# A change to a kernel

A Trainium2 kernel in raw Bass. Each change is traced through the code before it is run; then its result is given, and at the end why.

## The inputs

From the reference program:

~~~python
kernel_name = 'mk_gps_d2_gnn_r16_1bb50b'
~~~

The reference program's inputs, by name, type and shape:

~~~text
x: float32 [3125, 256]
src: int32 [100000]
dst: int32 [100000]
L0_gnn_W: float32 [256, 256]
L0_gnn_att_src: float32 [4, 64]
L0_gnn_att_dst: float32 [4, 64]
L0_gnn_bias: float32 [256]
L0_mix_ln1_g: float32 [256]
L0_mix_ln1_b: float32 [256]
L0_mix_Wx: float32 [256, 256]
L0_mix_bx: float32 [256]
L0_mix_Wq: float32 [32, 4]
L0_mix_Wk: float32 [32, 4]
L0_mix_Wv: float32 [32, 32]
L0_mix_Wo: float32 [256, 256]
L0_mix_bo: float32 [256]
L0_mix_ln2_g: float32 [256]
L0_mix_ln2_b: float32 [256]
L0_mix_W1: float32 [256, 1024]
L0_mix_b1: float32 [1024]
L0_mix_W2: float32 [1024, 256]
L0_mix_b2: float32 [256]
L0_ffn_Wr: float32 [256, 8]
L0_ffn_br: float32 [8]
L0_ffn_ln_g: float32 [8, 256]
L0_ffn_ln_b: float32 [8, 256]
L0_ffn_W1: float32 [8, 256, 1024]
L0_ffn_b1: float32 [8, 1024]
L0_ffn_W2: float32 [8, 1024, 256]
L0_ffn_b2: float32 [8, 256]
L1_gnn_W1: float32 [256, 512]
L1_gnn_a_src1: float32 [4, 128]
L1_gnn_a_dst1: float32 [4, 128]
L1_gnn_b1: float32 [512]
L1_gnn_W2: float32 [512, 512]
L1_gnn_a_src2: float32 [4, 128]
L1_gnn_a_dst2: float32 [4, 128]
L1_gnn_b2: float32 [512]
L1_gnn_W3: float32 [512, 256]
L1_gnn_a_src3: float32 [1, 256]
L1_gnn_a_dst3: float32 [1, 256]
L1_gnn_b3: float32 [256]
L1_gnn_M1: float32 [256, 256]
L1_gnn_mb1: float32 [256]
L1_gnn_M2: float32 [256, 128]
L1_gnn_mb2: float32 [128]
L1_gnn_M3: float32 [128, 256]
L1_gnn_mb3: float32 [256]
L1_mix_w_qkv: float32 [1536, 256]
L1_mix_w_out: float32 [256, 512]
L1_mix_b_out: float32 [256]
L1_ffn_sW1: float32 [256, 256]
L1_ffn_sb1: float32 [256]
L1_ffn_sW2: float32 [256, 128]
L1_ffn_sb2: float32 [128]
L1_ffn_sW3: float32 [128, 256]
L1_ffn_sb3: float32 [256]
L1_ffn_eW1: float32 [4, 256, 128]
L1_ffn_eb1: float32 [4, 128]
L1_ffn_eW2: float32 [4, 128, 64]
L1_ffn_eb2: float32 [4, 64]
L1_ffn_eW3: float32 [4, 64, 256]
L1_ffn_eb3: float32 [4, 256]
L1_ffn_gW: float32 [256, 4]
L1_ffn_gb: float32 [4]
~~~

## The kernel

This version passes the check below. Parts that the changes do not touch are left out, as marked.

~~~python
from contextlib import ExitStack
import concourse.bass as bass
from concourse import mybir
ALU = mybir.AluOpType
ACT = mybir.ActivationFunctionType
AX_X = mybir.AxisListType.X
F32 = mybir.dt.float32
BF16 = mybir.dt.bfloat16
I32 = mybir.dt.int32
ds = bass.ds
N = 3125
R = 125
T = N // R
U = 5
D = 256
# ... lines 16 to 22 stand in the diff
    return i * RING3.count(RING3[k]) + RING3[:k].count(RING3[k])
class Stage:
    def __init__(self, nc, name):
        self.nc, self.name, self.ctx, self.sems = nc, name, ExitStack(), []
    def __enter__(self):
        self.tick = self.sem("tick")
        return self
    def sb(self, name, shape, dt=F32):
        return self.ctx.enter_context(self.nc.sbuf_tensor(f"{self.name}_{name}", shape, dt))
    def ps(self, name, banks):
        return self.ctx.enter_context(self.nc.psum_tensor(f"{self.name}_{name}", [P, banks, 512], F32))
    def sem(self, name):
        h = self.nc.alloc_semaphore(f"{self.name}_{name}")
        self.sems.append(h)
        return h
# ... lines 38 to 47 left out
def wait_apart(eng, tick, sem, value):
    eng.wait_ge(sem, value)
    eng.sem_inc(tick, 1)
# ... lines 51 to 68 left out
def stage_edge_codes(nc, m, X, x_rows, x_in, sums):
    HB = EP // 8
    with Stage(nc, "codes") as s:
# ... lines 72 to 85 left out
        hot, counted, summed, prefix = s.sem("hot"), s.sem("counted"), s.sem("summed"), s.sem("prefix")
# ... lines 87 to 116 left out
        def _(dve):
# ... lines 118 to 125 left out
            nc.vector.scalar_tensor_tensor(out=edge[:], in0=dstf[:], scalar=float(N), in1=srcf[:], op0=ALU.mult, op1=ALU.add).then_inc(joined, 1)
# ... lines 127 to 132 left out
            with dve.Fori(0, 4) as i:
                for par in range(2):
# ... lines 135 to 138 left out
                    last.then_inc(hot, 1)
# ... lines 140 to 142 left out
            dve.wait_ge(counted, 8)
# ... lines 144 to 154 left out
        def _(pe):
            pe.sem_inc(spent, 2)
            with pe.Fori(0, 4) as i:
                for par in range(2):
                    pe.wait_ge(hot, i * 2 + par + 1)
# ... lines 160 to 162 left out
                    last.then_inc(counted, 1)
# ... lines 164 to 172 left out
class Prepared:
    def __init__(self, W1, ROWS, H, F, W):
        flat, self.H, self.F, self.W = W1.rearrange("p a n -> p (a n)"), H, F, W
        HF, SC = H * F, 2 * H
# ... lines 177 to 185 left out
    def fold(self, nc):
        HF, SC = self.H * self.F, 2 * self.H
# ... lines 188 to 193 left out
def stage_keys(nc, m, a, K, own, ownw, steps, X, sums, pre):
    G, W, HF = NW // R, pre.W, pre.H * pre.F
    with Stage(nc, "keys") as s:
# ... lines 197 to 207 left out
        off, offw, fives = s.sb("off", [P, R]), s.sb("offw", [P, R]), s.sb("fives", [P, T])
# ... lines 209 to 212 left out
        def _(sp):
# ... lines 214 to 217 left out
            sp.dma_start(pre.wg[:, :, 0:HF], a["L0_gnn_W"].rearrange("(c p) n -> p c n", p=P)).then_inc(gat_in, 16)
            for x, v in enumerate((a["L0_gnn_att_src"], a["L0_gnn_att_dst"])):
                sp.dma_start(pre.att[:, x, :], v.rearrange("h f -> (h f)").partition_broadcast(P)).then_inc(gat_in, 16)
            sp.dma_start(pre.bt, a["L0_gnn_bias"].partition_broadcast(R)).then_inc(gat_in, 16)
# ... lines 222 to 230 left out
        def _(dve):
# ... lines 232 to 255 left out
            nc.vector.tensor_copy(pre.spread[:, 2:4, :], bx[:].unsqueeze(2).to_broadcast([P, 2, R])).then_inc(spread_ready, 1)
# ... lines 257 to 273 left out
            flat = "p g e -> p (g e)"
# ... lines 275 to 279 left out
            nc.vector.tensor_reduce(cnt[:], inside[:].rearrange(flat), AX_X, ALU.add).then_inc(summed, 1)
# ... lines 281 to 283 left out
        def _(pe):
# ... lines 285 to 290 left out
            for k in range(2):
                nc.tensor.matmul(pss[0:R, 0, 0:W], pre.spread[:, 2 + k, :], pre.wb[:, k, :], start=(k == 0), stop=False)
            pe.wait_ge(copied_plain, 1)
            for x in range(2):
                last = nc.tensor.matmul(pss[0:R, 0, 0:W], pre.spread[:, x, :], pre.plain[:, x, :], start=False, stop=(x == 1))
# ... lines 296 to 303 left out
            nc.tensor.matmul(pss[0:1, 0, 0:1], cnt[:], m.ones[0:R, 0:1], start=True, stop=True).then_inc(total, 1)
        @block.scalar
        def _(act):
            act.wait_ge(joined, 1)
            for x in range(2):
                last = nc.scalar.activation(pre.plain[:, x, :], psj[:, x, 0:W], ACT.Copy)
            last.then_inc(copied_plain, 1)
            sums.root(act)
            for g in range(G):
# ... lines 313 to 332 stand in the diff
                for c in range(2):
                    for oh, c0 in ((ohq, 0), (ohb, 2)):
# ... lines 335 to 344 stand in the diff
                pe.wait_ge(hot, t + 1)
                for j, windows in JOBS:
                    w0, nw = windows[0], len(windows)
                    if t > 0:
                        pe.wait_ge(free, (t - 1) * 7 + j + 1)
                    nc.tensor.matmul(ps[0:R, j, 0:nw * R], own[:, t, :], ownw[:, w0:w0 + nw, :].rearrange("p w b -> p (w b)"), start=True, stop=False)
                    for x, w in enumerate(windows):
                        for c in range(2):
                            last = nc.tensor.matmul(ps[0:R, j, x * R:(x + 1) * R], ohq[:, t % 2, c, w // 2, :, w % 2], ohb[:, t % 2, c, w // 2, :, w % 2],
                                                    start=False, stop=(x == nw - 1 and c == 1))
# ... lines 355 to 363 stand in the diff
                for j, windows in JOBS:
# ... lines 365 to 373 stand in the diff
                sp.wait_ge(nl_ready, t + 1)
                tile_dma(sp, m.NLQ[:, t], nl[:, t % 2], nl_out[t % 2])
def await_counts(sp, nl_out):
    for n, x in enumerate(nl_out):
        sp.wait_ge(x, 32 * len(range(n, T, 2)))
def stage_counts_general(nc, m, wstart_rows, nl_out):
    BLOCKS = (EDGES + CAP - 1) // CAP
    with Stage(nc, "general") as s:
        wstart = s.sb("wstart", [P, NW])
# ... lines 383 to 394 stand in the diff
            with eng.If(eng.value_load(m.flag[0:1, 0:1], min_val=0, max_val=1)):
# ... lines 396 to 403 stand in the diff
            nc.vector.scalar_tensor_tensor(out=off[:], in0=m.pcol[0:R, 0:1], scalar=1.0 / QW, in1=off[:], op0=ALU.mult, op1=ALU.subtract)
            nc.vector.tensor_tensor(offw[:], m.iota[0:R, 0:R], offw[:], ALU.subtract)
            nc.vector.drain()
            for op in (ALU.add, ALU.subtract):
                nc.vector.tensor_scalar(off[:], off[:], ROUND, None, op)
                nc.vector.drain()
            nc.vector.tensor_scalar(own[:], m.iota[0:R, 0:T], off[:, 0:1], None, ALU.is_equal)
            for w in range(T):
                nc.vector.tensor_scalar(ownw[:, w, :], offw[:], float(W5 * w), None, ALU.is_equal)
            nc.vector.drain()
            with dve.Fori(0, T) as t:
                dve.wait_ge(out, t * 32 + 32)
                nc.vector.memset(nl[:], 0.0).then_inc(zeroed, 1)
                with dve.Fori(0, BLOCKS) as r:
                    dve.wait_ge(loaded, t * (16 * BLOCKS) + r * 16 + 16)
                    nc.vector.tensor_tensor(relq[:], e[:, :, 0].unsqueeze(1).to_broadcast([P, T, 2]),
                                            wstart[:, ds(t * T, T)].unsqueeze(2).to_broadcast([P, T, 2]), ALU.subtract)
# ... lines 421 to 425 left out
                    last.then_inc(hot, 1)
                    dve.wait_ge(full, t * BLOCKS + r + 1)
                    for j, windows in JOBS:
                        nw = len(windows)
                        view = nl[:, 4 * j:4 * j + nw, :].rearrange("p w b -> p (w b)")
                        last = nc.vector.tensor_tensor(view, view, ps[0:R, j, 0:nw * R], ALU.add)
                    last.then_inc(added, 1)
                nc.vector.drain()
# ... lines 434 to 447 stand in the diff
                    pe.wait_ge(hot, t * BLOCKS + r + 1)
                    for j, windows in JOBS:
                        for x, w in enumerate(windows):
                            for c in range(2):
                                last = nc.tensor.matmul(ps[0:R, j, x * R:(x + 1) * R], ohq[:, w, c], ohb[:, c], start=(c == 0), stop=(c == 1))
                    last.then_inc(full, 1)
        def sp_part(sp):
            await_counts(sp, nl_out)
            sp.dma_start(wstart[:], wstart_rows).then_inc(starts_in, 16)
            sp.sem_inc(out, 32)
            sp.sem_inc(added, 1)
            with sp.Fori(0, T) as t:
                with sp.Fori(0, BLOCKS) as r:
                    wait_apart(sp, s.tick, added, t * BLOCKS + r + 1)
# ... lines 462 to 468 stand in the diff
        def _(sp):
            either(sp, sp_part)
        @block.vector
        def _(dve):
            either(dve, dve_part)
        @block.scalar
        def _(act):
            either(act, act_part)
# ... lines 477 to 479 left out
class Stats:
# ... lines 481 to 485 left out
    def take(self, t, row):
        self.nc.vector.bn_stats(self.st[:, t, :], row)
# ... lines 488 to 509 left out
    def root(self, act):
        for n in range(1 if self.again is None else 2):
            act.wait_ge(self.var_ready, n + 1)
            self.nc.scalar.activation(self.std[:], self.var[:], ACT.Sqrt, bias=self.eps[:, 0:1]).then_inc(self.std_ready, 1)
# ... lines 514 to 529 left out
def stage_norm(nc, m, name, rows, mean, rstd, outT, out_rows=None, affine=None):
    with Stage(nc, name) as s:
        xn = s.sb("xn", [R, U, D])
        ps = s.ps("ps", U)
        normed, turned, free = s.sem("normed"), s.sem("turned"), s.sem("free")
# ... lines 535 to 539 left out
        def _(dve):
            with dve.Fori(0, T // U) as i:
                for k in range(U):
# ... lines 543 to 546 left out
                    nc.vector.tensor_scalar(xn[:, k, :], cols(rows[:, ds(t, 1), :]), mean[:, ds(t, 1)], rstd[:, ds(t, 1)],
                                            ALU.subtract, ALU.mult).then_inc(normed, 1)
        @block.tensor
        def _(pe):
            pe.sem_inc(turned, U)
            with pe.Fori(0, T // U) as i:
                for k in range(U):
                    t = i * U + k
                    pe.wait_ge(normed, t + 1)
                    pe.wait_ge(free, t + 1)
# ... lines 557 to 560 left out
        def _(act):
            act.sem_inc(free, U)
# ... lines 563 to 565 left out
            with act.Fori(0, T // U) as i:
                for k in range(U):
# ... lines 568 to 571 left out
                    else:
                        for c in range(2):
                            last = nc.scalar.activation(outT[:, c, ds(t * R, R)], ps[:, k, c * R:(c + 1) * R], ACT.Identity,
                                                        bias=gb[:, 2 + c:3 + c], scale=gb[:, c:c + 1])
                    last.then_inc(free, 1)
        if out_rows is not None:
            @block.gpsimd
            def _(pool):
                pool.sem_inc(kept, U)
                with pool.Fori(0, T // U) as i:
                    for k in range(U):
                        t = i * U + k
                        pool.wait_ge(normed, t + 1)
                        nc.gpsimd.tensor_copy(cols(out_rows[:, ds(t, 1), :]), xn[:, k, :]).then_inc(kept, 1)
CHUNKS, STRIDE = 8, 390
WIDE = N - (CHUNKS - 1) * STRIDE
def stage_linear(nc, name, xT, KC, w, bias, MC, func, outT):
    with Stage(nc, name) as s:
        wt, bt = s.sb("w", [P, KC, MC * P]), s.sb("b", [P, MC])
        ps = s.ps("ps", 2 * MC)
        loaded, full, free = s.sem("loaded"), s.sem("full"), s.sem("free")
        block = s.block()
        @block.sync
        def _(sp):
            sp.dma_start(wt[:], w.rearrange("(c p) n -> p c n", p=P)).then_inc(loaded, 16)
            sp.dma_start(bt[:], bias).then_inc(loaded, 16)
        @block.tensor
        def _(pe):
            pe.wait_ge(loaded, 32)
            with pe.Fori(0, CHUNKS // 2) as i:
                for par in range(2):
                    for o in range(MC):
                        pe.wait_ge(free, (i * 2 + par) * MC + o + 1)
# ... lines 605 to 607 left out
                        last.then_inc(full, 1)
        @block.scalar
        def _(act):
            act.sem_inc(free, 2 * MC)
            act.wait_ge(loaded, 32)
            with act.Fori(0, CHUNKS // 2) as i:
                for par in range(2):
                    for o in range(MC):
                        nc.scalar.drain()
                        act.wait_ge(full, (i * 2 + par) * MC + o + 1)
                        nc.scalar.activation(outT[:, o, ds((i * 2 + par) * STRIDE, WIDE)], ps[:, par * MC + o, 0:WIDE], func,
                                             bias=bt[:, o:o + 1]).then_inc(free, 1)
class RowProducts:
# ... lines 621 to 625 left out
        self.ps = s.ps("ps", 3 * len(outs))
        self.staged, self.full = s.sem("staged"), s.sem("full")
        self.free = [s.sem(f"free{n}") for n in range(readers)]
# ... lines 629 to 632 left out
    def stage(self, pool):
        nc = self.nc
        with pool.Fori(0, T // U) as i:
            for k in range(U):
# ... lines 637 to 639 left out
                for xT, chunks in self.sources:
                    K = xT.shape[0]
# ... lines 642 to 644 left out
    def multiply(self, pe):
        nc = self.nc
        pe.sem_inc(self.full, U)
        if self.setup is not None:
            self.setup(pe)
        with pe.Fori(0, T // U) as i:
            for k in range(U):
                t = i * U + k
                pe.wait_ge(self.staged, t + 1)
                for free in self.free:
                    pe.wait_ge(free, t + 1)
# ... lines 656 to 659 left out
                last.then_inc(self.full, 1)
    def read(self, eng, body, reader=0):
        eng.sem_inc(self.free[reader], 2)
        with eng.Fori(0, T // U) as i:
            for k in range(U):
                eng.wait_ge(self.full, i * U + k + 1 + U)
                body(i, k, i * U + k).then_inc(self.free[reader], 1)
def stage_gat_project(nc, m, g, feed, KC, w, att_s, att_d, bias, AL, HX, kept=None, ahead=None, folds=None):
    H, F, HF = g.heads, g.feat, g.heads * g.feat
    PARTS = max(HF // 256, 1)
    HP, WP = H // PARTS, HF // PARTS
    SC = 2 * H // PARTS
    from_rows = feed.shape[0] == N
    with Stage(nc, g.name + "p") as s:
# ... lines 674 to 680 left out
        ps = s.ps("ps", 3 * PARTS)
        loaded, folded, bias_in = s.sem("loaded"), s.sem("folded"), s.sem("bias_in")
        parts = KC if folds is not None else KC + 2
        staged, full, h_free, al_free = [s.sem(x) for x in ("staged", "full", "h_free", "al_free")]
# ... lines 685 to 688 left out
        def banks(k):
            return ps[0:R, RING3[k] * PARTS:(RING3[k] + 1) * PARTS, :]
        def weights(eng):
            for c in range(KC):
                eng.dma_start(wt[:, c, :, 0:WP], w[c * P:(c + 1) * P].rearrange("p (x n) -> p x n", x=PARTS)).then_inc(loaded, 16)
        @block.sync
        def _(sp):
            if folds is None:
# ... lines 697 to 699 left out
                sp.dma_start(bt[:], bias.partition_broadcast(R)).then_inc(bias_in, 16)
            if from_rows:
                for k in range(U):
                    tile_dma(sp, rows[:, k, :], feed[k * R:(k + 1) * R], rows_in[k])
                with sp.Fori(0, T // U - 1) as i:
                    for k in range(U):
                        wait_apart(sp, s.tick, turned, i * U + k + 1)
# ... lines 707 to 712 left out
        def _(pool):
            nc.gpsimd.memset(HX[:, :, :, F:F + 1], 1.0)
            if not from_rows:
                with pool.Fori(0, T // U) as i:
                    for k in range(U):
                        t = i * U + k
                        pool.wait_ge(full, t + 1)
                        nc.gpsimd.tensor_copy(xs[:, k], feed[:, :, ds(t * R, R)]).then_inc(staged, 1)
        @block.tensor
        def _(pe):
            pe.sem_inc(full, U)
# ... lines 724 to 732 left out
            def multiply(i, k):
# ... lines 734 to 736 left out
                pe.wait_ge(al_free, t + 1)
# ... lines 738 to 740 left out
                last.then_inc(full, 1)
# ... lines 742 to 760 left out
        def _(dve):
            if folds is not None:
                nc.vector.tensor_copy(wt[:, :, :, WP:WP + SC], folds.rearrange("p c (x n) -> p c x n", x=PARTS)).then_inc(folded, 1)
            else:
                dve.wait_ge(loaded, 16 * parts)
                for c in range(KC):
                    for j in range(2):
                        nc.vector.tensor_tensor(prod[:, j, :].rearrange("p (x n) -> p x n", x=PARTS), wt[:, c, :, 0:WP],
                                                att[:, j, :].rearrange("p (x n) -> p x n", x=PARTS), ALU.mult)
                    nc.vector.drain()
                    last = nc.vector.tensor_reduce(wt[:, c, :, WP:WP + SC], prod[:].rearrange("p j (h f) -> p (j h) f", h=H), AX_X, ALU.add)
                    if c < KC - 1:
                        nc.vector.drain()
                last.then_inc(folded, 1)
            dve.wait_ge(bias_in, 16)
            dve.sem_inc(al_free, 2)
            with dve.Fori(0, T // U) as i:
                for k in range(U):
                    t = i * U + k
                    wait_apart(dve, s.tick, full, t + 1 + U)
# ... lines 781 to 788 stand in the diff
            if folds is not None:
                weights(act)
                act.dma_start(bt[:], bias.partition_broadcast(R)).then_inc(bias_in, 16)
            if from_rows:
                with act.Fori(0, T // U) as i:
                    for k in range(U):
                        act.wait_ge(full, i * U + k + 1)
                        act.wait_ge(turned, i * U + k + 1)
                        nc.scalar.activation(xs[:, k].rearrange("p c n -> p (c n)"), pst[:, k % 2, 0:KC * R], ACT.Copy).then_inc(staged, 1)
GROUPS = [(0, 9, 3, 3), (9, 8, 2, 4), (17, 8, 2, 4)]
NG = len(GROUPS)
TURN = 6
def stage_gat_attend(nc, m, g, AL, HX, OUT, X=None, spare=None):
    H, F, HG = g.heads, g.feat, min(g.heads, 2)
    PASSES, UT, BODY = H // HG, HG * T, HG * TURN
    LOOPED = 4 if HG == 2 else 3
    W = HG * F
    with Stage(nc, g.name + "a") as s:
        als, nl = s.sb("als", [R, H, N]), s.sb("nl", [R, 2, N])
        as2 = s.sb("as2", [R, HG, N])[:] if spare is None else spare.rearrange("p (h n) -> p h n", h=HG)
        x = s.sb("x", [R, 3, N])
# ... lines 810 to 826 left out
        def spread_bank(h, c):
            banks, per = GROUPS[c][2:]
# ... lines 829 to 869 left out
        def _(sp):
            def counts(gt, p):
                t = gt - gt // T * T if isinstance(gt, int) else gt
                tile_dma(sp, nl[:, p, :], m.NL[ds(t * R, R)], nl_in[p])
            counts(0, 0)
            counts(1, 1)
            for q in range(PASSES):
                with sp.Fori(0, T // 2 - 1) as i:
                    for p in range(2):
                        wait_apart(sp, s.tick, masked, (q * T + i * 2 + p + 1) * HG)
                        counts(i * 2 + p + 2, (q + p) % 2)
                for t in range(T - 3, T):
                    if q * T + t + 2 < PASSES * T and (t == T - 3 or q < PASSES - 1):
                        sp.wait_ge(masked, (q * T + t + 1) * HG)
                        counts(q * T + t + 2, (q + t) % 2)
        @block.vector
        def _(dve):
            def score(q, i, k):
                b, j, t = ring(q, k), k % HG, i * TURN + k // HG
# ... lines 889 to 899 stand in the diff
                if q == 0:
                    dve.wait_ge(als_ready, (k + 1) * NG)
                    nc.vector.tensor_scalar(as2[:, k, :], als[:, k, :], 0.2, None, ALU.mult)
                    nc.vector.drain()
                else:
                    dve.wait_ge(scaled, (q - 1) * HG + k % HG + 1)
                score(q, 0, k)
            def invert(q, i, k):
                p = (q + k // HG) % 2
                dve.wait_ge(copied, (tile_of(q, i, k) + 1) * HG + 2)
                nc.vector.reciprocal(rec[:, p, :], raw[:, p, :, F]).then_inc(inverted, 1)
            dve.wait_ge(offset_ready, 1)
            for k in range(2):
                if k < HG:
# ... lines 914 to 917 left out
            def step(q, i, k):
                if exists(q, i, k, 2):
                    nq, ni, nk = ahead(q, i, k, 2)
                    if nq > q and nk < HG:
# ... lines 922 to 932 left out
        def _(act):
            def scale(q):
                act.wait_ge(als_ready, H * NG)
                for j in range(HG):
                    nc.scalar.activation(as2[:, j, :], als[:, q * HG + j, :], ACT.Copy, scale=0.2).then_inc(scaled, 1)
            def exponential(q, i, k, c):
# ... lines 939 to 941 left out
                nc.scalar.activation(x[:, b, c0:c1], x[:, b, c0:c1], ACT.Exp, bias=top[:, b:b + 1], scale=-1.0).then_inc(exped, 1)
            def weights(q, i, k, c):
                gi = unit(q, i, k) * NG + c
                a0, n, banks, per = GROUPS[c]
# ... lines 946 to 948 left out
                nc.scalar.activation(wt[:, side, 0:n * R].rearrange("p (b n) -> p b n", b=banks),
                                     pst[0:R, 3 * side:3 * side + banks, 0:per * R], ACT.Copy).then_inc(weighted, 1)
            def rows(q, i, k):
# ... lines 952 to 955 left out
                nc.scalar.activation(raw[:, (q + k // HG) % 2, k % HG, :], pso[0:R, unit(q, 0, k) % 2, 0:F + 1], ACT.Copy).then_inc(copied, 1)
# ... lines 957 to 961 left out
            for h in range(H):
                for c in range(NG):
                    act.wait_ge(spread, h * NG + c + 1)
                    nc.scalar.activation(spread_cols(als[:, h, :], c), spread_bank(h, c), ACT.Copy).then_inc(als_ready, 1)
# ... lines 966 to 990 left out
        def _(pool):
            nc.gpsimd.tensor_scalar(cd[:], AL[:, H:2 * H, :], 0.8, None, ALU.mult).then_inc(offset_ready, 1)
            def rows(q, i, p, gp):
# ... lines 994 to 996 left out
                if g.out == "elu" and not (q == 0 and isinstance(i, int) and i == 0):
                    wait_apart(pool, s.tick, y_out[gp], (i + (q * T + p) // 2) * 32)
                nc.gpsimd.tensor_tensor(yt.rearrange("p (h f) -> p h f", h=HG), raw[:, gp, :, 0:F],
                                        rec[:, gp, :].unsqueeze(2).to_broadcast([R, HG, F]), ALU.mult).then_inc(rows_free, 1)
                nc.gpsimd.drain()
                if g.out == "elu":
                    nc.gpsimd.tensor_scalar(low[:, gp, :], yt, 0.0, -3e38, ALU.min, ALU.max).then_inc(low_ready, 1)
# ... lines 1004 to 1030 left out
        def _(pe):
# ... lines 1032 to 1034 left out
            def turn(q, i, k, c):
                gi = unit(q, i, k) * NG + c
                a0, n, banks, per = GROUPS[c]
# ... lines 1038 to 1079 left out
def graph_attention(nc, m, g, AL, HX, OUT, X=None, spare=None):
# ... lines 1081 to 1205 left out
class SmallProduct:
    def __init__(self, nc, s, m, q, K, rows, X, banks=None):
        self.nc, self.m, self.q, self.K, self.rows, self.X = nc, m, q, K, rows, X
# ... lines 1209 to 1212 left out
        self.moved, self.full, self.free = s.sem("q_moved"), s.sem("sum_full"), s.sem("sum_free")
# ... lines 1214 to 1216 left out
    def ones(self, pool):
        pool.memset(self.qT[:], 1.0).then_inc(self.ones_set, 1)
    def multiply(self, pe):
        nc, K = self.nc, self.K
# ... lines 1221 to 1247 left out
    def add(self, dve, tiles=range(T)):
# ... lines 1249 to 1281 left out
            ps = s.ps("ps", 6)
# ... lines 1283 to 1367 left out
def stage_norm_logits(nc, m, name, rows, mean, rstd, outT, w, b, E, PR, kept=None):
    RINGS = 4
    with Stage(nc, name) as s:
        wt, bt = s.sb("w", [P, 2, E]), s.sb("b", [R, E])
        xn = s.sb("xn", [R, RINGS, D]) if kept is None else None
        ps, psl = s.ps("ps", RINGS), s.ps("psl", 1)
        loaded, normed, turned, copied, full = [s.sem(n) for n in ("loaded", "normed", "turned", "copied", "full")]
        block = s.block()
        def row(t):
# ... lines 1377 to 1382 left out
        def _(dve):
            for t in range(T):
                if kept is None and t >= RINGS:
                    dve.wait_ge(turned, t - RINGS + 1)
                nc.vector.tensor_scalar(row(t), rows[:, t, :], mean[:, t:t + 1], rstd[:, t:t + 1], ALU.subtract, ALU.mult).then_inc(normed, 1)
            dve.wait_ge(loaded, 32)
            dve.wait_ge(full, 1)
            nc.vector.tensor_tensor(PR, psl[0:R, 0, 0:T * E].rearrange("p (t e) -> p t e", t=T), bt[:].unsqueeze(1).to_broadcast([R, T, E]), ALU.add)
        @block.tensor
        def _(pe):
# ... lines 1393 to 1411 left out
            last.then_inc(full, 1)
        @block.scalar
        def _(act):
            for t in range(T):
                act.wait_ge(turned, t + 1)
                nc.scalar.activation(outT[:, :, t * R:(t + 1) * R], ps[:, t % RINGS, 0:2 * R].rearrange("p (c n) -> p c n", c=2), ACT.Copy).then_inc(copied, 1)
class GateMath:
# ... lines 1419 to 1427 left out
    def compute(self, dve):
        nc, PR, E, GATE, PICK = self.nc, self.PR, self.E, self.GATE, self.PICK
        wide = [R, T, E]
        drain = nc.vector.drain
# ... lines 1432 to 1441 left out
        nc.vector.tensor_tensor(PR, PR, self.spread(self.red[:]), ALU.subtract).then_inc(self.step, 1)
# ... lines 1443 to 1462 left out
        if self.second_softmax:
            nc.vector.tensor_reduce(self.red[:], PR, AX_X, ALU.max)
            drain()
            nc.vector.tensor_tensor(PR, PR, self.spread(self.red[:]), ALU.subtract).then_inc(self.step, 1)
# ... lines 1467 to 1485 left out
def stage_front(nc, m, g, X, nl_out, mean, rstd, again, XN, AL, HX, MIX, pre):
    H, F = g.heads, g.feat
    HF, SC, W = H * F, 2 * H, MIX.shape[2] - 1
    XS, RINGS = 4, 3
    with Stage(nc, "front") as s:
        s.sems.extend(nl_out)
# ... lines 1492 to 1494 left out
        normed, turned, copied, full, mix_out, gat_out, score_out = [s.sem(n) for n in ("normed", "turned", "copied", "full", "mix_out", "gat_out", "score_out")]
        block = s.block()
        @block.sync
        def _(sp):
            await_counts(sp, nl_out)
# ... lines 1500 to 1504 left out
        def _(dve):
            def norm(t):
                nc.vector.tensor_scalar(XN[:, t, :], X[:, t, :], mean[:, t:t + 1], rstd[:, t:t + 1], ALU.subtract, ALU.mult).then_inc(normed, 1)
            for t in range(XS):
                norm(t)
            for t in range(T):
                if t + XS < T:
                    norm(t + XS)
                dve.wait_ge(full, t + 1)
                nc.vector.scalar_tensor_tensor(out=MIX[:, t, 0:W], in0=psm[0:R, t % RINGS, 0:W], scalar=again[:, t:t + 1], in1=bm,
                                               op0=ALU.mult, op1=ALU.add).then_inc(mix_out, 1)
# ... lines 1516 to 1522 stand in the diff
                pe.wait_ge(normed, t + 1)
                if t > 1:
                    pe.wait_ge(copied, t - 1)
                for c in range(2):
                    last = nc.tensor.transpose(pst[:, t % 2, c * R:(c + 1) * R], XN[:, t, c * P:(c + 1) * P], m.ident[0:R, 0:R])
                last.then_inc(turned, 1)
            def products(t):
                pe.wait_ge(copied, t + 1)
                if t >= RINGS:
                    for out in (mix_out, gat_out, score_out):
                        pe.wait_ge(out, t - RINGS + 1)
                for to, right, n in ((psm, wm, W), (psg, wg, HF + SC)):
                    for c in range(2):
                        last = nc.tensor.matmul(to[0:R, t % RINGS, 0:n], xs[:, t % XS, c, :], right[:, c, :], start=(c == 0), stop=(c == 1))
                last.then_inc(full, 1)
# ... lines 1538 to 1544 left out
        def _(act):
            for t in range(T):
                act.wait_ge(turned, t + 1)
                if t >= XS:
                    act.wait_ge(full, t - XS + 1)
                nc.scalar.activation(xs[:, t % XS].rearrange("p c n -> p (c n)"), pst[:, t % 2, 0:2 * R], ACT.Copy).then_inc(copied, 1)
# ... lines 1551 to 1553 left out
def stage_dense_product(nc, m, a, w1, w2, w_in, ROWS_, mean, rstd, X, layers):
    MH, JOBS_, GROUPS_, XR = 8, 16, T // U, U + 1
    with Stage(nc, "mlp") as s:
# ... lines 1557 to 1578 left out
        def _(dve):
# ... lines 1580 to 1588 left out
            def norm(j):
                for k in range(U):
# ... lines 1591 to 1593 left out
                    nc.vector.tensor_scalar(xn[:, t % XR, :], ROWS_[:, t, :], mean[:, t:t + 1], rstd[:, t:t + 1], ALU.subtract, ALU.mult).then_inc(normed, 1)
# ... lines 1595 to 1658 left out
        def _(act):
            act.wait_ge(small_in, 48)
            for j in range(GROUPS_):
                for k in range(U):
                    t = j * U + k
                    act.wait_ge(turned, t + 1)
                    for c in range(2):
                        last = nc.scalar.activation(xT[:, j % 2, c, k * R:(k + 1) * R], pst[:, t % 2, c * R:(c + 1) * R], ACT.Identity,
                                                    bias=gb[:, 2 + c:3 + c], scale=gb[:, c:c + 1])
# ... lines 1668 to 1680 left out
def stage_route(nc, m, XN, AGAIN, GATE, PICK, TOKEN, PLACE, WGT, EID):
    E = 8
    with Stage(nc, "route") as s:
# ... lines 1684 to 1690 left out
        ps, psi = s.ps("ps", 2), s.ps("psi", 1)
        counted, normed, placed, listed, rows_out = [s.sem(x) for x in ("counted", "normed", "placed", "listed", "rows_out")]
        block = s.block()
        flat, byexpert = "p e t -> p (e t)", "p e t -> p t e"
# ... lines 1695 to 1953 left out
def stage_linear_attention(nc, m, a, xT, WEFF, vectors, X):
# ... lines 1955 to 1957 left out
    with ExitStack() as cc:
        DOTS = cc.enter_context(nc.sbuf_tensor("lin_DOTS", [P, PAIRS, P], F32))[:]
        with Stage(nc, "lina") as s:
# ... lines 1961 to 1964 left out
            ps, psd = s.ps("ps", 6), s.ps("psd", 1)
            rows, rows_in = s.sb("rows", [R, 2, D]), s.sem("rows_in")
            loaded, centred, full, free, v_free, squared, var_ready, std_ready, k_ready, v_ready, dotted = [
# ... lines 1968 to 2001 left out
            def _(dve):
# ... lines 2003 to 2013 left out
                def scale(t):
# ... lines 2015 to 2054 left out
        with Stage(nc, "linb") as s:
            wq, wo = s.sb("wq", [P, PAIRS, D]), s.sb("wo", [P, PAIRS, D])
            mo = s.sb("mo", [P, PAIRS, D])
            ps, psw = s.ps("ps", PAIRS), s.ps("psw", 2)
            loaded, full, moved, done = s.sem("loaded"), s.sem("full"), s.sem("moved"), s.sem("done")
# ... lines 2060 to 2115 left out
def stage_last_ffn(nc, m, a, xT, PR, X, OUT, GB):
    E, PAIRS_ = 4, 2
    with Stage(nc, "ffn") as s:
# ... lines 2119 to 2144 left out
        PARTS = 2 + PAIRS_
# ... lines 2146 to 2233 left out
        def _(act):
            def evacuate(j, n):
# ... lines 2236 to 2243 left out
                nc.scalar.activation(to, psh[:, job % 4, 0:c1 - c0], ACT.Relu, bias=bias).then_inc(h_ready, 1)
            gm.exponential(act, 0)
            act.wait_ge(w_in, 16 * (E + 3))
            for n in range(JOBS_):
# ... lines 2248 to 2253 left out
                if FIRST_TURN <= n < FIRST_TURN + len(FOURS):
# ... lines 2255 to 2257 left out
                    nc.scalar.activation(gT[0:E, FOURS[g][0] * R:FOURS[g][0] * R + w], pst[0:E, 0, 0:w], ACT.Copy).then_inc(gate_moved, 1)
# ... lines 2259 to 2285 left out
def build(nc, a, out):
# ... lines 2287 to 2298 left out
    with ExitStack() as ctx:
        def sb(name, shape, dt=F32, c=ctx):
            return c.enter_context(nc.sbuf_tensor(name, shape, dt))
# ... lines 2302 to 2308 left out
        m.ident, m.iota, m.below, m.ones = take(P), take(P), take(P), take(P)
# ... lines 2310 to 2313 left out
        AL, ROWS = sb("AL", [R, 2 * 4, T])[:], sb("HX", [P, T * 4 * (P + 1)])[:]
        def rows_of(g):
            return ROWS[0:R, 0:T * g.heads * (g.feat + 1)].rearrange("p (t h f) -> p t h f", t=T, h=g.heads)
        with ExitStack() as cx:
# ... lines 2318 to 2322 left out
                block = s.block()
                @block.sync
                def _(sp):
                    sp.dma_start(C[:], a["consts"]).then_inc(loaded, 16)
                    sp.wait_ge(loaded, 16)
            g0 = Gat("g0", 4, 64, "relu")
            with ExitStack() as c1:
                XN, AGAIN = sb("XN0", [R, T, D], F32, c1)[:], sb("AGAIN0", [R, T], F32, c1)[:]
# ... lines 2331 to 2337 stand in the diff
                    c.enter_context(first.ctx)
                    sums = Stats(nc, first, MEAN, RSTD, AGAIN)
                    sums.sems = first.sems
                    stage_edge_codes(nc, m, X, x_rows, x_in, sums)
# ... lines 2342 to 2348 stand in the diff
                with ExitStack() as c2:
                    MIX = sb("MIX", [R, T, 2 * 32 + D + 1], F32, c2)[:]
                    stage_front(nc, m, g0, X, nl_out, MEAN, RSTD, AGAIN, XN, AL, rows_of(g0), MIX, pre)
                    stage_mix(nc, m, a, MIX, XN, MEAN, RSTD, ahead, mlp_in)
                stage_dense_product(nc, m, a, W1, W2, mlp_in, XN, MEAN, RSTD, X,
                                    [(a[f"L1_gnn_W{n}"], a[f"L1_gnn_a_src{n}"], a[f"L1_gnn_a_dst{n}"], WA[n]) for n in (1, 2, 3)])
            graph_attention(nc, m, g0, AL, rows_of(g0), None, X, ROWS[0:R, T * 4 * 65:T * 4 * 65 + 2 * N])
            with ExitStack() as c:
                GATE, PICK = sb("GATE0", [R, 8, T], F32, c)[:], sb("PICK", [R, 8, T], F32, c)[:]
                TOKEN, PLACE, WGT = sb("TOKEN", [P, NT], I32, c)[:], sb("PLACE", [P, NT], I32, c)[:], sb("WGT", [P, NT], F32, c)[:]
                EID, AGAIN = sb("EID", [1, NT], I32, c)[:], sb("AGAIN", [R, T], F32, c)[:]
# ... lines 2360 to 2363 left out
                with ExitStack() as c1:
                    XN, XT = sb("XN1", [R, T, D], F32, c1)[:], sb("XT1", [P, 2, N], F32, c1)[:]
                    stage_stats(nc, "st3", X, MEAN, RSTD, None, AGAIN)
                    PR = sb("PR0", [R, T, 8], F32, c1)[:]
                    stage_norm_logits(nc, m, "nm3", X, MEAN, RSTD, XT, a["L0_ffn_Wr"], a["L0_ffn_br"], 8, PR, XN)
# ... lines 2369 to 2372 left out
            with ExitStack() as c:
                XT, WEFF = sb("XT2", [P, 2, N], F32, c)[:], sb("WEFF", [P, 2, D], F32, c)[:]
# ... lines 2375 to 2382 left out
        with ExitStack() as c:
# ... lines 2384 to 2391 left out
            XT, PR = sb("XT3", [P, 2, N], F32, c)[:], sb("PR1", [R, T, 4], F32, c)[:]
# ... lines 2393 to 2437 left out
~~~

## The check

Each version is built for the chip and then run in the instruction-level simulator with its race detector on. The run must end, and the outputs must be finite and agree with the reference within bounds. A version can fail by a data race, a semaphore race, a deadlock, NaN or inf, wrong values, a read of memory that it has not written, or a refusal by the build. The simulator fills memory that was never written with NaN and refuses most reads of bytes that still belong to an earlier tile.

## Change 1, to the kernel above

~~~diff
--- before.py
+++ after.py
@@ -16,7 +16,6 @@
 P = 128
 CUT = 112
 EPS = 1e-5
-NEG = 1e30
 ROUND = 12582912.0
 RING3 = [0, 1, 0, 1, 2]
 def uses(i, k):
@@ -313,20 +312,15 @@
                 act.wait_ge(turned, g + 1)
                 nc.scalar.activation(K[:, :, g * W5:(g + 1) * W5, 0:T], pst[:, g, 0:4 * R].rearrange("p (j t w) -> p j t w", j=4, t=W5), ACT.Copy)
 JOBS = [(j, range(4 * j, min(4 * j + 4, T))) for j in range(7)]
-TINY = 2.0 ** -60
-def stage_counts(nc, m, K, own, ownw, steps, nl, ln, nl_out, pre):
+def stage_counts(nc, m, K, own, ownw, steps, nl, nl_out, pre):
     with Stage(nc, "counts") as s:
         ohb, ohq = s.sb("ohb", [P, 2, 2, PAIRS, R, 2], BF16), s.sb("ohq", [P, 2, 2, PAIRS, QW, 2], BF16)
         ps = s.ps("ps", 7)
-        neg = s.sb("neg", [R, 2])
-        hot, full, free, both_ready, nl_ready = s.sem("hot"), s.sem("full"), s.sem("free"), s.sem("both_ready"), s.sem("nl_ready")
+        hot, full, free, nl_ready = s.sem("hot"), s.sem("full"), s.sem("free"), s.sem("nl_ready")
         block = s.block()
         @block.vector
         def _(dve):
             numbers = steps.unsqueeze(1).to_broadcast([P, PAIRS, R, 2])
-            def lowered(t):
-                dve.wait_ge(both_ready, t + 1)
-                nc.vector.tensor_tensor(nl[:, t % 2], nl[:, t % 2], ln[:, t % 2], ALU.subtract).then_inc(nl_ready, 1)
             for t in range(T):
                 if t > 1:
                     dve.wait_ge(full, (t - 1) * 7)
@@ -335,10 +329,7 @@
                         code = K[:, c0 + c, t, :].rearrange("p (x y) -> p x y", y=2).unsqueeze(2).to_broadcast([P, PAIRS, R, 2])
                         last = nc.vector.tensor_tensor(oh[:, t % 2, c], code, numbers, ALU.is_equal)
                 last.then_inc(hot, 1)
-                if t > 0:
-                    lowered(t - 1)
             pre.fold(nc)
-            lowered(T - 1)
         @block.tensor
         def _(pe):
             for t in range(T):
@@ -355,9 +346,6 @@
                     last.then_inc(full, 1)
         @block.scalar
         def _(act):
-            nc.scalar.activation(neg[:, 0:1], m.ones[0:R, 0:1], ACT.Copy, scale=NEG)
-            nc.scalar.activation(neg[:, 1:2], m.ones[0:R, 0:1], ACT.Copy, scale=TINY)
-            nc.scalar.drain()
             for t in range(T):
                 if t > 1:
                     act.wait_ge(nl_out[t % 2], (t // 2) * 32)
@@ -365,9 +353,8 @@
                     act.wait_ge(full, t * 7 + j + 1)
                     w0, nw = windows[0], len(windows)
                     counted = ps[0:R, j, 0:nw * R].rearrange("p (w b) -> p w b", b=R)
-                    nc.scalar.activation(ln[:, t % 2, w0:w0 + nw, :], counted, ACT.Ln, bias=neg[:, 1:2])
-                    nc.scalar.activation(nl[:, t % 2, w0:w0 + nw, :], counted, ACT.Relu, bias=neg[:, 0:1], scale=-NEG).then_inc(free, 1)
-                nc.scalar.drain().then_inc(both_ready, 1)
+                    nc.scalar.activation(nl[:, t % 2, w0:w0 + nw, :], counted, ACT.Ln).then_inc(free, 1)
+                nc.scalar.drain().then_inc(nl_ready, 1)
         @block.sync
         def _(sp):
             for t in range(T):
@@ -383,12 +370,12 @@
         e = s.sb("e", [P, 2, 2])
         relq = s.sb("relq", [P, T, 2])
         ohb, ohq = s.sb("ohb", [P, 2, R], BF16), s.sb("ohq", [P, T, 2, QW], BF16)
-        nl, ln = s.sb("nl", [R, T, R]), s.sb("ln", [R, T, R])
-        off, offw, ownw, neg = s.sb("off", [R, 1]), s.sb("offw", [R, R]), s.sb("ownw", [R, T, R]), s.sb("neg", [R, 2])
+        nl = s.sb("nl", [R, T, R])
+        off, offw, ownw = s.sb("off", [R, 1]), s.sb("offw", [R, R]), s.sb("ownw", [R, T, R])
         tcol, own = s.sb("tcol", [R, T]), s.sb("own", [R, T])
         ps = s.ps("ps", 7)
         loaded, hot, full, added, zeroed = [s.sem(x) for x in ("loaded", "hot", "full", "added", "zeroed")]
-        starts_in, counted, logged, finished, out = [s.sem(x) for x in ("starts_in", "counted", "logged", "finished", "out")]
+        starts_in, counted, logged, out = [s.sem(x) for x in ("starts_in", "counted", "logged", "out")]
         block = s.block()
         iota = m.iota[:, 0:R]
         def either(eng, body):
@@ -396,8 +383,6 @@
                 body(eng)
         def dve_part(dve):
             dve.wait_ge(starts_in, 16)
-            nc.vector.memset(neg[:, 0:1], NEG)
-            nc.vector.memset(neg[:, 1:2], TINY)
             floor_div(nc, offw[:], m.pcol[0:R, 0:1].to_broadcast([R, R]), T * QW)
             nc.vector.tensor_scalar(off[:], offw[:, 0:1], float(T), None, ALU.mult)
             nc.vector.drain()
@@ -434,14 +419,10 @@
                 flat = "p w b -> p (w b)"
                 nc.vector.scalar_tensor_tensor(out=nl[:].rearrange(flat), in0=ownw[:].rearrange(flat), scalar=own[:, ds(t, 1)],
                                                in1=nl[:].rearrange(flat), op0=ALU.mult, op1=ALU.add).then_inc(counted, 1)
-                dve.wait_ge(logged, t + 1)
-                nc.vector.tensor_tensor(nl[:], nl[:], ln[:], ALU.subtract).then_inc(finished, 1)
         def act_part(act):
             with act.Fori(0, T) as t:
                 act.wait_ge(counted, t + 1)
-                nc.scalar.activation(ln[:], nl[:], ACT.Ln, bias=neg[:, 1:2])
-                nc.scalar.activation(nl[:], nl[:], ACT.Relu, bias=neg[:, 0:1], scale=-NEG)
-                nc.scalar.drain().then_inc(logged, 1)
+                nc.scalar.activation(nl[:], nl[:], ACT.Ln).then_inc(logged, 1)
         def pe_part(pe):
             with pe.Fori(0, T) as t:
                 with pe.Fori(0, BLOCKS) as r:
@@ -462,7 +443,7 @@
                     wait_apart(sp, s.tick, zeroed, t + 1)
                     at = sp.snap(r * CAP)
                     sp.dma_start(e[:], m.QB[ds(at, CAP)].rearrange("(p c) k -> p c k", p=P)).then_inc(loaded, 16)
-                wait_apart(sp, s.tick, finished, t + 1)
+                wait_apart(sp, s.tick, logged, t + 1)
                 tile_dma(sp, m.NLQ[:, ds(t, 1)].rearrange("p o w b -> p (o w) b"), nl[:], out)
             sp.wait_ge(out, 32 + 32 * T)
         @block.sync
@@ -781,8 +762,7 @@
                     nc.vector.tensor_tensor(HX[:, ds(t, 1), :, 0:F].rearrange("p o (x h) f -> p (o x) h f", x=PARTS),
                                             banks(k)[:, :, 0:WP].rearrange("p x (h f) -> p x h f", h=HP),
                                             bt[:].rearrange("p (x h f) -> p x h f", x=PARTS, h=HP), ALU.add).then_inc(h_free, 1)
-                    nc.vector.tensor_scalar(AL[:, 0:2 * H, ds(t, 1)].rearrange("p (x n) o -> p x (n o)", x=PARTS), banks(k)[:, :, WP:WP + SC],
-                                            -1.0, None, ALU.mult).then_inc(al_free, 1)
+                    nc.vector.tensor_copy(AL[:, 0:2 * H, ds(t, 1)].rearrange("p (x n) o -> p x (n o)", x=PARTS), banks(k)[:, :, WP:WP + SC]).then_inc(al_free, 1)
         @block.scalar
         def _(act):
             act.sem_inc(h_free, 2)
@@ -889,11 +869,11 @@
                 h = q * HG + j
                 dve.wait_ge(turned, unit(q, i, k) * NG + NG)
                 nc.vector.scalar_tensor_tensor(out=x[:, b, :], in0=als[:, h, :], scalar=cd[:, h:h + 1, ds(t, 1)].rearrange("p a b -> p (a b)"),
-                                               in1=as2[:, j, :], op0=ALU.add, op1=ALU.min)
+                                               in1=as2[:, j, :], op0=ALU.add, op1=ALU.max)
                 nc.vector.drain()
                 if j == 0:
                     wait_apart(dve, s.tick, nl_in[(q + k // HG) % 2], (i * TURN // 2 + (q * T + k // HG) // 2) * 32 + 32)
-                nc.vector.tensor_tensor_reduce(out=x[:, b, :], in0=x[:, b, :], in1=nl[:, (q + k // HG) % 2, :], scale=1.0, scalar=3e38,
+                nc.vector.tensor_tensor_reduce(out=x[:, b, :], in0=x[:, b, :], in1=nl[:, (q + k // HG) % 2, :], scale=-1.0, scalar=3e38,
                                                op0=ALU.add, op1=ALU.min, accum_out=top[:, b:b + 1])
                 nc.vector.drain().then_inc(masked, 1)
             def first(q, k):
@@ -1516,7 +1496,7 @@
                 rows, scores = psg[0:R, t % RINGS, 0:HF], psg[0:R, t % RINGS, HF:HF + SC]
                 nc.vector.tensor_tensor(HX[:, t, :, 0:F], rows.rearrange("p (h f) -> p h f", h=H), bt.rearrange("p (h f) -> p h f", h=H),
                                         ALU.add).then_inc(gat_out, 1)
-                nc.vector.tensor_scalar(AL[:, 0:SC, t], scores, -1.0, None, ALU.mult).then_inc(score_out, 1)
+                nc.vector.tensor_copy(AL[:, 0:SC, t], scores).then_inc(score_out, 1)
         @block.tensor
         def _(pe):
             def turn(t):
@@ -2331,7 +2311,6 @@
                 W1 = sb("W1", [P, 2, 4 * D], F32, c1)[:]
                 pre = Prepared(W1, ROWS, g0.heads, g0.feat, 2 * 32 + D)
                 nl = ROWS[0:R, T * 4 * 65:T * 4 * 65 + 2 * N].rearrange("p (k w b) -> p k w b", k=2, w=T)
-                ln = XN.rearrange("p t d -> p (t d)")[:, 0:2 * N].rearrange("p (k w b) -> p k w b", k=2, w=T)
                 nl_out = [nc.alloc_semaphore(f"nl_out{n}") for n in range(2)]
                 with ExitStack() as c:
                     first = Stage(nc, "sums")
@@ -2342,7 +2321,7 @@
                     K, steps = sb("K", [P, 4, T, TE], BF16, c)[:], sb("steps", [P, R, 2], BF16, c)[:]
                     own, ownw = sb("own", [P, T, R], BF16, c)[:], sb("ownw", [P, T, R], BF16, c)[:]
                     stage_keys(nc, m, a, K, own, ownw, steps, X, sums, pre)
-                    stage_counts(nc, m, K, own, ownw, steps, nl, ln, nl_out, pre)
+                    stage_counts(nc, m, K, own, ownw, steps, nl, nl_out, pre)
                 stage_counts_general(nc, m, a["c_wstart"], nl_out)
                 W2, mlp_in = sb("W2", [P, 8, D], F32, c1)[:], nc.alloc_semaphore("mlp_w_in")
                 ahead = [(W1, a["L0_mix_W1"].rearrange("(c p) n -> p c n", p=P)), (W2, a["L0_mix_W2"].rearrange("(c p) n -> p c n", p=P))]
~~~

### Trace

1. Hunks in order.
 - `NEG` and `TINY` go.
 - `stage_counts`: drops `ln`, `neg`, `both_ready` and DVE `lowered`. ACT now writes `nl` by one `ACT.Ln` with no bias, then a drain that increments `nl_ready`.
 - `stage_counts_general`: drops `ln`, `neg`, `finished`. ACT does `Ln` in place on `nl` with `logged`, and SP waits `logged`.
 - `stage_gat_project` and `stage_front`: the AL writes become a `tensor_copy` from PSUM instead of a multiply by -1.
 - `stage_gat_attend`: `ALU.min` becomes `ALU.max`, and the reduce's `scale` goes from 1.0 to -1.0.
 - `build`: the `ln` view of XN and its argument go.

2. Does ACT overwrite an `nl` slot still being stored? The slot is `t % 2`. For t=0 and 1 there is no wait and both slots are fresh. At t=2 the wait is `nl_out[0] >= 32`, the store of tile 0. At t=12 it is `nl_out[0] >= 192`, six stores. At t=24 it is `nl_out[0] >= 384`, twelve stores (tiles 0 to 22). `act.wait_ge(nl_out[t % 2], (t // 2) * 32)` covers every reuse.

3. Does SP read `nl` before the seven Ln writes land? The increment sits on `nc.scalar.drain().then_inc(nl_ready, 1)`. The Trainium skill's PSUM page says a drain waits for the engine to go fully idle, so an increment there is a completion signal. SP waits `nl_ready >= t + 1`, 1 through 25, with one increment per tile. The removed DVE pass also read `nl` and `ln`. No reader remains, so no wait is missing.

4. PSUM reuse: for t>0, PE waits `free >= (t-1)*7 + j + 1`. At t=1, j=0 that is 1, incremented by the Ln that reads bank 0. At t=24, j=6 it is 168, the last bank of tile 23. Only one activation now reads each bank and it carries the increment, so PE cannot write a bank under a read. ACT waits `full >= t*7 + j + 1`, and `full` rises once per job.

5. DVE used to be held by `both_ready`. Can it now overrun `ohq` and `ohb`? At t=2 it waits `full >= 7`, all of tile 0. At t=24 it waits 161, all of tiles 0 to 22. Slot `t % 2` was last read by tile t-2, which that count covers. `pre.fold(nc)` follows the last one-hot on the same queue. Its body is left out; no printed hunk moves what it reads, and the removed waits concerned `nl`/`ln` only.

6. General stage, when taken: `counted` t+1 comes from the DVE instruction that finishes `nl`, ACT does the in-place Ln, and `logged` t+1 releases the store. The next `memset(nl)` waits `out >= t*32 + 32`. For t=1 that is 64: the initial 32 plus the store of tile 0. The store follows Ln, so `memset` also follows Ln. For t=24 it needs 800, with 24 stores done. SP's final wait is 832. No cycle appears.

7. Signs. Before: AL = -s, x = min(-(a+0.8d), -0.2a) + nl, with nl = -ln(count). After: AL = s, x = max(a+0.8d, 0.2a) + ln(count), then multiplied by -1. With scale applied to the op0 result before the min accumulation, both give the same x and the same `top`. `cd` is 0.8 of AL and `as2` is 0.2 of `als` in both q branches, so both are linear and follow the sign. The Exp keeps `bias=top`, `scale=-1.0`. Both printed AL writers changed. Nonzero counts therefore agree.

8. Operands: `tensor_copy` reads PSUM and writes SBUF fp32, with the same views as the old `tensor_scalar`. Space shrinks. Remaining uses of `NEG`, `TINY` or `ln` in omitted lines cannot be seen; the printed uses are all removed.

9. Zero counts. `nl` covers R target rows by N=3125 sources for each tile, and a sparse graph leaves nearly every count at 0. Before, Ln received `count + 2**-60`, about -41.6 at zero, and Relu of `1e30 - 1e30*count` gave 1e30 there. Every value was finite. Now the line is `nc.scalar.activation(nl[...], counted, ACT.Ln)`, so the argument is exactly 0.0.

10. What is ln(0) here? The activation pages say ±0 goes to a per-function special result, without giving Ln's. Mathematically it is -inf, and the simulator's natural log gives that. The first tile at t=0, j=0 already writes it to `nl[:, 0]`, and `tile_dma` carries it to `m.NLQ` in DRAM.

11. Does the infinity reach an output? x = finite + (-inf) = -inf, times -1 = +inf. The min accumulation starts from 3e38. `own`/`ownw` give each row a self count of at least 1, so `top` is finite. Exp then sees -inf + top = -inf and gives 0; the skill's ScalarE page records -Inf to 0 for exp. No inf - inf or 0*inf is seen in the printed chain, and the turned x is already exponentiated. Final values would match. The infinity stays intermediate: `nl`, NLQ, the loaded `nl`, and `x`.

12. Weighing. Ordering, counts and signs close. The one certain new fact is non-finite data in SBUF and DRAM from the first tile, on every schedule. The old code kept everything finite through `TINY` and 1e30, and the check treats inf on the way as a failure. The forecast is an infinity at the first Ln of a zero count. The rival outcome is a pass, should only the outputs be tested for finiteness, since exp turns the infinity into 0.

Verdict before the run: it produces NaN or inf (chance of passing: 40 in 100).

### Result

The version produced NaN or inf.

~~~text
NonfiniteError: dt.float32@counts_ps_set:[[3584, 125], [1, 500]]_acted has 61840 nonfinite elements, 98.944%
~~~

## Trying a fix

Steps 9 and 10 found it. `counts_ps_set` with 3584 = 7 * 512, 125 partitions and 500 = 4 * 125 columns is one full bank view of `counted`; `ACT.Ln` turned 61840 of its 62500 elements, 98.944%, non-finite. The general stage's in-place `Ln` repeats the slip.

~~~diff
--- before.py
+++ after.py
@@ -313,8 +313,10 @@
                 nc.scalar.activation(K[:, :, g * W5:(g + 1) * W5, 0:T], pst[:, g, 0:4 * R].rearrange("p (j t w) -> p j t w", j=4, t=W5), ACT.Copy)
 JOBS = [(j, range(4 * j, min(4 * j + 4, T))) for j in range(7)]
+TINY = 2.0 ** -60
 def stage_counts(nc, m, K, own, ownw, steps, nl, nl_out, pre):
     with Stage(nc, "counts") as s:
         ohb, ohq = s.sb("ohb", [P, 2, 2, PAIRS, R, 2], BF16), s.sb("ohq", [P, 2, 2, PAIRS, QW, 2], BF16)
         ps = s.ps("ps", 7)
+        tiny = s.sb("tiny", [R, 1])
         hot, full, free, nl_ready = s.sem("hot"), s.sem("full"), s.sem("free"), s.sem("nl_ready")
         block = s.block()
@@ -347,4 +349,6 @@
         @block.scalar
         def _(act):
+            nc.scalar.activation(tiny[:], m.ones[0:R, 0:1], ACT.Copy, scale=TINY)
+            nc.scalar.drain()
             for t in range(T):
                 if t > 1:
@@ -354,5 +358,5 @@
                     w0, nw = windows[0], len(windows)
                     counted = ps[0:R, j, 0:nw * R].rearrange("p (w b) -> p w b", b=R)
-                    nc.scalar.activation(nl[:, t % 2, w0:w0 + nw, :], counted, ACT.Ln).then_inc(free, 1)
+                    nc.scalar.activation(nl[:, t % 2, w0:w0 + nw, :], counted, ACT.Ln, bias=tiny[:, 0:1]).then_inc(free, 1)
                 nc.scalar.drain().then_inc(nl_ready, 1)
         @block.sync
@@ -372,5 +376,5 @@
         ohb, ohq = s.sb("ohb", [P, 2, R], BF16), s.sb("ohq", [P, T, 2, QW], BF16)
         nl = s.sb("nl", [R, T, R])
-        off, offw, ownw = s.sb("off", [R, 1]), s.sb("offw", [R, R]), s.sb("ownw", [R, T, R])
+        off, offw, ownw, tiny = s.sb("off", [R, 1]), s.sb("offw", [R, R]), s.sb("ownw", [R, T, R]), s.sb("tiny", [R, 1])
         tcol, own = s.sb("tcol", [R, T]), s.sb("own", [R, T])
         ps = s.ps("ps", 7)
@@ -384,4 +388,5 @@
         def dve_part(dve):
             dve.wait_ge(starts_in, 16)
+            nc.vector.memset(tiny[:], TINY)
             floor_div(nc, offw[:], m.pcol[0:R, 0:1].to_broadcast([R, R]), T * QW)
             nc.vector.tensor_scalar(off[:], offw[:, 0:1], float(T), None, ALU.mult)
@@ -423,5 +428,5 @@
             with act.Fori(0, T) as t:
                 act.wait_ge(counted, t + 1)
-                nc.scalar.activation(nl[:], nl[:], ACT.Ln).then_inc(logged, 1)
+                nc.scalar.activation(nl[:], nl[:], ACT.Ln, bias=tiny[:, 0:1]).then_inc(logged, 1)
         def pe_part(pe):
             with pe.Fori(0, T) as t:
~~~

Each `Ln` now gets count + 2**-60: zero gives about -41.6, while counts of 1 or more keep their fp32 value. The bias is written before a drain, or before `counted`. The new risk is the weaker mask: 3125 absent edges at 2**-60 total about 3e-15, before score gaps multiply them. Only a gap well above 20 would show in the outputs. One [R, 1] column is less space than the removed `neg`. A pass is likely. Chance of passing: 85 in 100.

The patched version passed the check.

The run bears out the cause: with a bias of 2**-60 the version passed; it was not run on a chip. "one full bank view" is loose: the view takes 500 of a bank's 512 columns. The patch cures the fault. It gives up the hard mask: an absent edge weighs 2**-60 times its exponential, not 0. The general stage runs under `m.flag`, so its hunk is not proven alone.

## Why change 1 failed

The deciding rule, shown by the message, is that a non-finite activation result fails the run, whatever a later Exp makes of it. Before the change, `bias=neg[:, 1:2]` kept the argument of `Ln` above 0, and the finite Relu of about 1e30 made the mask.

On the chip, ±0 goes to a per-function special result, and these simulator runs do not measure the one for Ln. The Trainium skill's ScalarE page gives Exp of -Inf as 0, measured, so harm there is unclear.

The trace in hindsight. The forecast was right. Steps 9 and 10 decided it: the argument is "exactly 0.0", written at "t=0, j=0". Recounted: the `nl_out` waits of 192 and 384, `free` at 168, `full` at 161, `out` at 64, 800 and 832 all hold.

Step 10 took the simulator's log of zero to be -inf; the message supports that it is non-finite and does not give the value. Step 12's doubt, whether only outputs are tested, is settled: the activation's own result is tested.

Step 7 assumed how `scale` enters the reduce; the patched version keeps those lines and passes, which supports it. Step 5 rested on the left-out body of `fold`. Step 11's claim that final values would match was not run, since the patched version puts about -41.6 where that step had an infinity.

To carry over. When a change drops the bias of an `ACT.Ln` over counts or other data that can be exactly 0, work out the result at 0. This check rejects a non-finite activation result even where a later Exp would turn it into 0.
